# A change to a kernel

A Trainium2 kernel in raw Bass. Each change is traced through the code before it is run; then its result is given, and at the end why.

## The inputs

From the reference program:

~~~python
kernel_name = 'mk_vit_tower_d2_tok_img768_r4_fd49d6'
~~~

The reference program's inputs, by name, type and shape:

~~~text
x: float32 [8, 3, 64, 64]
L0_tok_W0: float32 [64, 48]
L0_tok_b0: float32 [64]
L0_tok_W1: float32 [64, 192]
L0_tok_b1: float32 [64]
L0_tok_W2: float32 [64, 768]
L0_tok_b2: float32 [64]
L0_tok_Wf: float32 [192, 192]
L0_tok_bf: float32 [192]
L0_tok_idx0: int32 [4096]
L0_tok_idx1: int32 [1024]
L0_tok_idx2: int32 [256]
L0_attn_w_in: float32 [576, 192]
L0_attn_w_out: float32 [192, 192]
L0_ffn_router_w: float32 [8, 192]
L0_ffn_w1: float32 [8, 192, 768]
L0_ffn_w2: float32 [8, 768, 192]
L1_attn_W_attn: float32 [192, 576]
L1_attn_b_attn: float32 [576]
L1_attn_P_q: float32 [192, 96]
L1_attn_P_k: float32 [192, 96]
L1_attn_P_v: float32 [192, 96]
L1_attn_W_back: float32 [96, 192]
L1_attn_W_proj: float32 [192, 192]
L1_attn_b_proj: float32 [192]
L1_ffn_Wr: float32 [8, 192]
L1_ffn_W1: float32 [8, 768, 192]
L1_ffn_b1: float32 [8, 768]
L1_ffn_W2: float32 [8, 192, 768]
L1_ffn_b2: float32 [8, 192]
L1_ffn_sW1: float32 [768, 192]
L1_ffn_sb1: float32 [768]
L1_ffn_sW2: float32 [192, 768]
L1_ffn_sb2: float32 [192]
~~~

## The kernel

This version passes the check below. Parts that the changes do not touch are left out, as marked.

~~~python
import concourse.bass as bass
import numpy as np
from concourse import mybir
from contextlib import ExitStack
F32 = mybir.dt.float32
BF16 = mybir.dt.bfloat16
F16 = mybir.dt.float16
I32 = mybir.dt.int32
U32 = mybir.dt.uint32
U8 = mybir.dt.uint8
ALU = mybir.AluOpType
ACT = mybir.ActivationFunctionType
AX = mybir.AxisListType
B, CH, IMG = 8, 3, 64
S, D = 256, 192
T = B * S
P = 128
# ... lines 18 to 20 left out
EMB = 64
H = 12
# ... lines 23 to 25 left out
E, FF = 8, 768
# ... lines 27 to 34 left out
    def __init__(self, eng, sem, turn=None, each=0):
        self.eng, self.sem, self.n, self.turn, self.each = eng, sem, 0, turn, each
# ... lines 37 to 42 left out
class Core:
    def __init__(self, nc, ctx):
        self.nc, self.ctx, self.sems, self.kept, self.done = nc, ctx, [], [], []
# ... lines 46 to 48 left out
        self.identb = self.sb("identb", [P, P], BF16)
# ... lines 50 to 54 left out
    def sb(self, name, shape, dt=F32, ctx=None, side="left"):
        return (ctx or self.ctx).enter_context(self.nc.sbuf_tensor(name, shape, dt, side=side))
    def ps(self, name, shape, dt=F32, ctx=None):
        return (ctx or self.ctx).enter_context(self.nc.psum_tensor(name, shape, dt))
    def sem(self, name):
        self.sems.append(self.nc.alloc_semaphore(name))
        return self.sems[-1]
    def lasting(self, name):
        self.kept.append(self.nc.alloc_semaphore(name))
# ... lines 64 to 71 left out
    def reuse_semaphores(self, last=False):
# ... lines 73 to 79 left out
    def __init__(self, c, a, tag, first, last, ctx, buffers=3, stage=None, places=None, pieces=None, early=0, shared=0):
        self.c, self.a, self.first, self.last = c, a, first, last
# ... lines 82 to 146 left out
class Pieces:
    WIDTH = (2 * FF, FC * D)
    COUNT = 2 * E
# ... lines 150 to 177 left out
        before = [m for m in range(n) if self.PLACE[m] == self.PLACE[n]]
# ... lines 179 to 246 left out
def embed(c, a, scratch, out, proj, xnT, vf, views, scale_of, weigher):
    nc = c.nc
    XS = 4096.0
    EACH = 6
    xn, xs, qk, raw, pad, magic, early, rest = views
    st, sc, top, peak, col, wi = c.stats, proj.sc, proj.top, proj.peak, proj.col, proj.wi
    with ExitStack() as s:
# ... lines 254 to 259 left out
        r0 = rest[:, T + pixels:T + pixels + 2 * B * EMB].rearrange("p (a b f) -> p a b f", a=2, b=B)
# ... lines 261 to 292 left out
        turned, kept, summed, shifted, planted, mixed, zkept, hkept, fused, measured = (
            c.sem(n) for n in ("tok_turned", "tok_kept", "tok_summed", "tok_shifted", "tok_planted", "tok_mixed",
                               "tok_zkept", "tok_hkept", "tok_fused", "tok_measured"))
        folded, wkept, sown, bkept, zset, crossed, widened, raised = (
# ... lines 297 to 320 left out
        with nc.Block(no_gpsimd_drain=True) as block:
# ... lines 322 to 505 left out
            def _(act):
# ... lines 507 to 524 left out
                def take(i, m0, m1):
                    for m in range(m0, m1):
                        n = i * EACH + m
                        act.wait_ge(multiplied, n + 1)
                        if m < 4:
                            act.activation(qk_of(i, m), po[0:DC, n % 4, :].rearrange("p (b t) -> p b t", b=4), ACT.Copy,
                                           scale=1.0 / XS).then_inc(taken, 1)
                        else:
                            act.activation(v_of(i, m - 4), pair(po[:, n % 4]), ACT.Copy, scale=1.0 / XS)\
                               .then_inc(taken, 1)
# ... lines 535 to 559 left out
                def keep(half, m, bank):
                    act.wait_ge(fused, 4 * half + m + 1)
                    act.activation(tiles[:, half, 2 * m:2 * m + 2, :], pair(bank), ACT.Copy).then_inc(hkept, 1)
# ... lines 563 to 752 left out
def attention0(c, a, scratch, out, proj, pieces, held):
# ... lines 754 to 756 left out
    with ExitStack() as s:
# ... lines 758 to 761 left out
        flat = room[:].rearrange("p b w -> p (b w)").bitcast(BF16)
# ... lines 763 to 771 left out
        with ExitStack() as s1:
# ... lines 773 to 800 left out
            NR, COUNT, LAST = 6, B * H * 2, 8
# ... lines 802 to 810 left out
            with ExitStack() as s2:
# ... lines 812 to 816 left out
                def score(pe, n, k, padded=None):
                    g, img = n % 3, k % B
                    if img < PADDED:
                        if img and padded:
                            pe.wait_ge(padded, 2 * img)
                        for qt in range(2):
                            for j in range(4):
                                r0, t0 = 32 * j, img * S
# ... lines 825 to 838 left out
                scored, read, chain, peaked, reduced, xrounded, lifted, padded, rounded, stored = (
                    c.sem(f"a0m_{n}") for n in ("scored", "read", "chain", "peaked", "reduced", "xrounded", "lifted",
                                                "padded", "rounded", "stored"))
# ... lines 842 to 947 left out
                with nc.Block(no_gpsimd_drain=True) as block:
                    @block.tensor
                    def _(pe):
# ... lines 951 to 953 left out
                        for n in range(2):
# ... lines 955 to 960 left out
                            last.then_inc(turned, 1)
# ... lines 962 to 973 left out
                    def _(act):
# ... lines 975 to 986 left out
                        act.activation(flat_lg, rc[:, 0:COUNT], ACT.Ln, scale=col["i_a"]).then_inc(logged, 1)
                    @block.vector
                    def _(dve):
# ... lines 990 to 1024 left out
                        v.tensor_reduce(top[:, 6:7], rc[:, COUNT - LAST:COUNT + 1], AX.X, ALU.max).then_inc(peaked, 1)
# ... lines 1026 to 1036 left out
                        for n in range(2):
                            dve.wait_ge(turned, n + 1)
# ... lines 1039 to 1041 left out
            with ExitStack() as s2:
# ... lines 1043 to 1047 left out
                copied = c.sem("a0c_copied")
                mxc = c.sb("a0_mxc", [P, B], F32, s2)
                pt = c.ps("a0_pt", [P, 3, 2, 2, S], F32, s2)
                pc = c.ps("a0_pc", [P, 2, 512], F32, s2)
                shifted = c.sem("a0c_shifted")
                raised, rounded, mixed = ([c.sem(f"a0c_{n}{j}") for j in range(3)]
                                          for n in ("raised", "rounded", "mixed"))
                taken = (c.sem("a0c_taken0"), c.sem("a0c_taken1"))
# ... lines 1056 to 1059 left out
                with nc.Block(no_gpsimd_drain=True) as block:
# ... lines 1061 to 1066 left out
                    def _(pe):
                        def shift(i, n):
                            j = n % 3
                            pe.wait_ge(raised[j], i * 4 + n // 3)
# ... lines 1071 to 1081 left out
                        def mix(i, n):
                            j, par = n % 3, n // 6
                            pe.wait_ge(rounded[j], i * 4 + n // 3 + 1)
                            if n % 6 == 0:
                                pe.wait_ge(copied, i * 2 + par + 1)
                                pe.wait_ge(taken[par], i)
                            for k in range(2):
                                h = 2 * (n % 6) + k
                                for qt in range(2):
                                    for kt in range(2):
                                        last = nc.tensor.matmul(
                                            pc[:, par, qt * D + h * HD0:qt * D + (h + 1) * HD0],
                                            at[:, j, k, kt, qt * P:(qt + 1) * P],
                                            vnow[:, par, kt, h * HD0:(h + 1) * HD0],
                                            start=(kt == 0), stop=(kt == 1))
                            last.then_inc(mixed[j], 1)
# ... lines 1098 to 1115 left out
                    def _(act):
                        def turn(i):
                            for n in range(12):
# ... lines 1119 to 1121 left out
                                act.activation(e[:, j], pt[:, j], ACT.Exp, scale=col["s_s"]).then_inc(raised[j], 1)
# ... lines 1123 to 1126 left out
                    def _(dve):
                        v = nc.vector
                        def take(i, par):
                            for j in range(3):
                                dve.wait_ge(mixed[j], i * 4 + 2 * par + 2)
                            v.tensor_reduce(mxc[:, bass.ds(i * 2 + par, 1)], pc[:, par, 0:2 * D], AX.X, ALU.max,
                                            apply_absolute_value=True).then_inc(measured, 1)
                            v.tensor_copy(ctx0[:, bass.ds(i * 4 + 2 * par, 2), :],
                                          pc[:, par, 0:2 * D].rearrange("p (t d) -> p t d", t=2))\
                             .then_inc(taken[par], 1)
                        def fetch(i, par):
                            v.tensor_copy(vnow[:, par], vi[:, bass.ds(i * 4 + 2 * par, 2), :]).then_inc(copied, 1)
                        def turn(i, first=False, last=False):
                            for n in range(12):
                                j = n % 3
                                dve.wait_ge(raised[j], i * 4 + n // 3 + 1)
                                dve.wait_ge(mixed[j], i * 4 + n // 3)
# ... lines 1144 to 1161 left out
                        dve.wait_ge(taken[0], B // 2)
                        dve.wait_ge(taken[1], B // 2)
# ... lines 1164 to 1169 left out
            with ExitStack() as s2:
# ... lines 1171 to 1185 left out
                pb = c.ps("a0_pb", [P, 2, 1024], BF16, s2)
# ... lines 1187 to 1190 left out
                chain, peaked, reduced, rounded, turned, kept, taken, multiplied, ykept, scaled, lifted, summed, \
                    middled, squared, spread, rooted, inverted, raised, rdone, back, added, measured, warmed = (
# ... lines 1193 to 1197 left out
                with nc.Block(no_gpsimd_drain=True) as block:
# ... lines 1199 to 1208 left out
                    def _(pe):
                        def turn_context(g):
# ... lines 1211 to 1218 left out
                            last.then_inc(turned, 1)
                        def project(g):
                            if g < 2:
                                pe.wait_ge(kept, g + 1)
                            else:
                                pe.wait_ge(taken, g - 1)
# ... lines 1225 to 1244 left out
                        for g in range(4):
                            if g < 2:
                                pe.wait_ge(rdone, 1)
                            else:
                                pe.wait_ge(raised, 3)
# ... lines 1250 to 1257 left out
                    def _(act):
                        def keep(b):
                            act.wait_ge(multiplied, b + 1)
                            act.activation(y[:, b % 2, (b // 2) * 512:(b // 2 + 1) * 512], py[:, b % 4, :],
                                           ACT.Copy).then_inc(ykept, 1)
                        act.activation(rt[:], c.ident[0:DC, 0:2], ACT.Sqrt).then_inc(warmed, 1)
                        pieces.frame(act)
                        for g in range(2):
                            act.wait_ge(turned, g + 1)
# ... lines 1267 to 1290 left out
                        act.wait_ge(inverted, 1)
                        for k in range(2):
                            act.activation(dy[:, k, EARLY:T], dy[:, k, EARLY:T], ACT.Identity, bias=magic[:, 0:1],
                                           scale=rt[:, k:k + 1]).then_inc(raised, 1)
                        act.wait_ge(raised, 2)
                        act.activation(ri[:, :, EARLY:T], dy[:, :, EARLY:T], ACT.Identity, bias=magic[:, 1:2])\
                           .then_inc(raised, 1)
# ... lines 1298 to 1300 left out
                    def _(dve):
# ... lines 1302 to 1321 left out
                        for g in range(2, 4):
                            dve.wait_ge(turned, g + 1)
                            v.tensor_copy(cT[:, :, g * 512:(g + 1) * 512],
                                          pb[0:DC, g % 2, :].rearrange("p (k t) -> p k t", k=2)).then_inc(taken, 1)
# ... lines 1326 to 1365 left out
                        v.tensor_scalar(rt[:], rs[:], col["i_r"][0:DC], None, ALU.mult).then_inc(inverted, 1)
                        dve.wait_ge(inverted, 1)
# ... lines 1368 to 1389 left out
def experts(c, a, scratch, layer, total_d, prepared=None, following=None, back=None, pieces=None):
# ... lines 1391 to 1399 left out
    NV, PARTS = 4, 3
    xn_d = scratch["xn"]
    W = 2 * FF
    with ExitStack() as s:
# ... lines 1404 to 1419 left out
        with ExitStack() as s1:
# ... lines 1421 to 1441 left out
            both = c.sb(f"{L}_both", [P, NT + 1, E], BF16, s1)
# ... lines 1443 to 1486 left out
            (spread, rooted, normed, xhigh, xlow, turned, kept_a, kept_v, stored, rsplit, scored, chain, leveled,
             raised, chosen, placed, marked, listed) = (
                c.sem(f"{L}r_{n}") for n in ("spread", "rooted", "normed", "xhigh", "xlow", "turned", "kept_a", "kept_v",
# ... lines 1490 to 1510 left out
            with nc.Block(no_gpsimd_drain=True) as block:
                @block.gpsimd
                def _(pool):
                    def split_router(pool):
# ... lines 1515 to 1519 left out
                        nc.gpsimd.tensor_copy(rwp[:, :, PARTS - 1, :], rw[:]).then_inc(rsplit, 1)
# ... lines 1521 to 1526 left out
                def _(sp):
# ... lines 1528 to 1551 left out
                    if not layer:
                        sp.dma_start(numbers, a["numbers"].rearrange("p (q m) -> p q m", m=2 * NT)).then_inc(numbered, 16)
                        sp.wait_ge(turned, 8)
# ... lines 1555 to 1574 left out
                def _(pe):
# ... lines 1576 to 1580 left out
                    for g in range(8):
# ... lines 1582 to 1588 left out
                        last.then_inc(turned, 1)
# ... lines 1590 to 1596 left out
                    last.then_inc(scored, 1)
# ... lines 1598 to 1632 left out
                def _(act):
# ... lines 1634 to 1653 left out
                    def keep(g):
                        act.wait_ge(turned, g + 1)
                        act.activation(xT[:, :, g * S:(g + 1) * S],
                                       ptx[:, g % 4, 0:3 * S].rearrange("p (k t) -> p k t", k=3), ACT.Copy)\
                           .then_inc(kept_a, 1)
# ... lines 1659 to 1683 left out
                    else:
                        act.wait_ge(leveled, 1)
                        act.activation(ex[:], lg[:], ACT.Exp, scale=1.0 / XS).then_inc(raised, 1)
                    act.wait_ge(leveled, 2)
                    act.activation(gate[:, :, 1], gate[:, :, 0], ACT.Exp, scale=1.0 / XS).then_inc(raised, 1)
# ... lines 1689 to 1707 left out
                def _(dve):
# ... lines 1709 to 1733 left out
                    def keep(g):
                        dve.wait_ge(turned, g + 1)
                        v.tensor_copy(xT[:, :, g * S:(g + 1) * S],
                                      ptx[:, g % 4, 0:3 * S].rearrange("p (k t) -> p k t", k=3)).then_inc(kept_v, 1)
# ... lines 1738 to 1743 left out
                    def split_router():
# ... lines 1745 to 1748 left out
                        v.tensor_copy(rwp[:, :, PARTS - 1, :], rw[:]).then_inc(rsplit, 1)
# ... lines 1750 to 1773 left out
                    def gates_of():
                        dve.wait_ge(raised, 1 if layer else 2)
# ... lines 1776 to 1782 left out
                        flat = gates[:].rearrange("p k t -> p (k t)")
# ... lines 1784 to 1794 left out
                    dve.wait_ge(scored, 1)
# ... lines 1796 to 1807 left out
                    v.tensor_tensor(both[:, 0:NT, :], oh[:, 0], oh[:, 1], ALU.add).then_inc(chosen, 1)
# ... lines 1809 to 1909 left out
        with ExitStack() as s1:
# ... lines 1911 to 1931 left out
            with nc.Block(no_gpsimd_drain=True) as block:
# ... lines 1933 to 1970 left out
                def _(pe):
# ... lines 1972 to 2034 left out
                    def bounded(i, u):
# ... lines 2036 to 2171 left out
        self.py = c.ps("sh_py", [P, 2, 512], F32, ctx)
# ... lines 2173 to 2282 left out
class Halves:
    WIDTH = (2 * FF, FC * D)
    COUNT, FRONT, RAW, PARTS = 2 * E, 7, 4, 3
    def __init__(self, c, a, scratch, ctx):
# ... lines 2287 to 2290 left out
        self.put = [c.sem(f"hv_put{i}") for i in range(self.PARTS)]
# ... lines 2292 to 2303 left out
    def high(self, act, n):
        raw, parts, scale = self.tiles(n)
        act.wait_ge(self.fetched[n % self.RAW], 16 * (n // self.RAW + 1))
        if n >= self.PARTS:
            self.wait_put(act, n - self.PARTS)
# ... lines 2309 to 2317 left out
    def store(self, sp, n):
        sp.wait_ge(self.lowered, n + 1)
        sp.dma_start(self.scratch["w2h" if n % 2 else "w1h"][n // 2].rearrange("p (r w) -> p r w", r=2),
                     self.tiles(n)[1]).then_inc(self.put[n % self.PARTS], 16)
    def wait_put(self, eng, n):
        eng.wait_ge(self.put[n % self.PARTS], 16 * (n // self.PARTS + 1))
class Folded:
    PARTS = 3
    KS = PARTS * HD1
    def __init__(self, c, a, ctx):
        self.c, self.a = c, a
        self.wa = c.sb("a1_wa", [DC, 2, 3, D + 1], F32, ctx)
        self.pm = c.sb("a1_pm", [DC, 2, 3, DK], F32, ctx)
        self.wb = c.sb("a1_wb", [DC, 2, DK], F32, ctx)
# ... lines 2332 to 2345 stand in the diff
            self.c.sem(f"a1f_{n}") for n in ("loaded", "cleared", "folded", "peaked", "reduced", "scaled", "back",
                                             "high", "low", "copied", "chain"))
# ... lines 2348 to 2354 stand in the diff
        rows = DC + m
        src = self.wc1[0:rows, part, m, 0:2 * DK].rearrange("p (h d) -> p h d", h=2 * H)
        return src.unsqueeze(2).to_broadcast([rows, 2 * H, self.PARTS, HD1])
    def triple(self, part, m):
        return self.wch[0:DC + m, part, m, :, :, 0:self.KS].rearrange("p r h (c d) -> p (r h) c d", c=self.PARTS)
    def clear(self, pool):
        pool.memset(self.wch, 0.0).then_inc(self.cleared, 1)
    def fold(self, pe, pq):
        pe.wait_ge(self.loaded, self.COUNT)
# ... lines 2364 to 2375 left out
    def high(self, act, pq):
# ... lines 2377 to 2383 left out
        for m in range(2):
            act.wait_ge(self.whigh, m + 1)
            act.activation(self.triple(0, m), self.copies(0, m), ACT.Copy).then_inc(self.copied, 1)
        act.wait_ge(self.wfolded, 1)
        act.wait_ge(self.copied, 4)
# ... lines 2389 to 2392 left out
    def low(self, dve, pq):
# ... lines 2394 to 2411 left out
        link(v.tensor_scalar(self.mask[:], self.mask[:], wscale, wscale, ALU.mult, ALU.mult))
# ... lines 2413 to 2417 left out
        for m in range(2):
            dve.wait_ge(self.wlow, m + 1)
            v.tensor_copy(self.triple(1, m), self.copies(1, m)).then_inc(self.copied, 1)
        dve.wait_ge(self.copied, 4)
def attention1(c, a, scratch, weights, back):
    nc = c.nc
    PARTS = 3
    KS = PARTS * HD1
    VW = HD1 + 1
    COLS = 4 * 32
    XS, DOWN, ROW = 4096.0, 2.0 ** -22, float(2 ** 15)
# ... lines 2429 to 2434 stand in the diff
        cx = c.sb("a1_cx", [P, NT, H, HD1], F32, s)
        halves = Halves(c, a, scratch, s)
        def columns_of(t, h):
            first = h // 4 * COLS + h % 4 * 32
            return vv[:, t, first:first + 32]
# ... lines 2440 to 2442 left out
        with ExitStack() as s1:
            qs = c.sb("a1_qs", [P, GROUPS, T], F16, s1)
            ks = c.sb("a1_ks", [P, GROUPS, T], F16, s1)
            with ExitStack() as s2:
# ... lines 2447 to 2460 left out
                EACH = 2 * GROUPS + 1
# ... lines 2462 to 2465 left out
                with nc.Block(no_gpsimd_drain=True) as block:
# ... lines 2467 to 2488 left out
                    def _(pe):
                        def turn_rows(g):
# ... lines 2491 to 2498 left out
                            last.then_inc(turned, 1)
# ... lines 2500 to 2544 left out
                    def _(act):
# ... lines 2546 to 2549 left out
                        def x_high(g):
                            act.wait_ge(turned, g + 1)
# ... lines 2552 to 2554 left out
                        def take(i, z0=0, z1=EACH):
                            for z in range(z0, z1):
                                n = i * EACH + z
                                act.wait_ge(multiplied, n + 1)
                                if z < 2 * GROUPS:
                                    r, u = z // GROUPS, scores_before(n)
                                    if u >= 3:
                                        act.wait_ge(kept, u - 2)
                                    act.activation(him[:, u % 3, :], pq[:, n % 4, :], ACT.Identity,
                                                   bias=rowc[:, 2 + r:3 + r], scale=rowc[:, r:r + 1])\
                                       .then_inc(masked, 1)
                                    if z % 3 == 2 and 2 * i + z // 3 < Halves.FRONT:
                                        halves.scale(act, 2 * i + z // 3)
                                    elif z % 3 == 0 and 2 * i + z // 3 < Halves.FRONT:
                                        halves.high(act, 2 * i + z // 3)
                                else:
                                    act.wait_ge(cleared, 3)
                                    src = pq[:, n % 4, 0:4 * DK].rearrange("p (t u j d) -> p t u j d", t=4, u=GROUPS, j=4)
                                    for u in range(GROUPS):
                                        last = act.activation(own(4 * i, 4 * i + 4, 0, HD1)[:, :, u], src[:, :, u],
                                                              ACT.Identity, scale=vscale)
                                    last.then_inc(vkept, 1)
# ... lines 2577 to 2596 left out
                    def _(dve):
# ... lines 2598 to 2622 left out
                        def take(i, z0=0, z1=2 * GROUPS):
                            for z in range(z0, z1):
                                n = i * EACH + z
                                r, g, u = z // GROUPS, z % GROUPS, scores_before(n)
                                dve.wait_ge(masked, u + 1)
                                v.scalar_tensor_tensor((qs, ks)[r][:, g, i * 512:(i + 1) * 512], pq[:, n % 4, :],
                                                       DOWN, him[:, u % 3, :], ALU.mult, ALU.subtract)\
                                 .then_inc(kept, 1)
# ... lines 2631 to 2657 left out
            with ExitStack() as s2:
                neg = c.sb("a1_neg", [P, B, 2, H], F32, s2)
                parts = c.sb("a1_parts", [P, B, 2, 4, PARTS, GROUPS], F16, s2)
                rows = c.sb("a1_rows", [PARTS * H, T], F16, s2)
# ... lines 2662 to 2669 left out
                def take_rows(sp, part):
                    t0, t1 = (img * S for img in SPANS[part])
                    sp.wait_ge(moved, 16 * (part + 1))
                    for j in range(4):
                        n = j * PARTS * GROUPS
                        sp.dma_start(qs[32 * j + KS:32 * j + KS + PARTS, :, t0:t1],
                                     rows_d[n:n + PARTS * GROUPS, t0:t1].rearrange("(r g) t -> r g t", r=PARTS))\
# ... lines 2677 to 2684 stand in the diff
                        c.sem(f"a1m_{n}") for n in ("scored", "chain", "split", "turned", "kept", "pchain", "warm"))
                    read = (c.sem("a1m_read0"), c.sem("a1m_read1"))
                    LAST = [GROUPS * img1 - 1 for _, img1 in SPANS]
                    HOMES = (1 - LAST[0] % 2, 0)
                    def bank(part):
                        img0, img1 = SPANS[part]
                        return pa[0:PARTS * H, HOMES[part]].rearrange("r a b -> r (a b)").bitcast(F16)[
                            :, 0:(img1 - img0) * S]
                    with nc.Block(no_gpsimd_drain=True) as block:
# ... lines 2694 to 2717 left out
                        def _(act):
                            for n in range(Halves.FRONT, Halves.COUNT):
                                halves.high(act, n)
                                halves.scale(act, n)
                                if n == Halves.COUNT - 4:
                                    t0, t1 = (img * S for img in SPANS[0])
                                    act.wait_ge(turned, 1)
# ... lines 2725 to 2730 left out
                        def _(pool):
                            for n in range(Halves.FRONT - 1, Halves.COUNT):
                                if n == Halves.COUNT - 5:
# ... lines 2734 to 2736 left out
                        def _(pe):
                            def score(n):
# ... lines 2739 to 2742 left out
                                for qt in range(2):
                                    for hh in range(4):
                                        r0, at0 = 32 * hh, img * S
                                        nc.tensor.matmul(pa[:, j, hh, qt * P:(1 + 2 * qt) * P],
                                                         qs[r0:r0 + KS, g, at0 + qt * P:at0 + (qt + 1) * P],
# ... lines 2748 to 2754 stand in the diff
                                img0, img1 = SPANS[part]
                                pe.wait_ge(split, part + 1)
                                if part == 0:
                                    pe.wait_ge(read[HOMES[0]], (LAST[0] + 3) // 2 + 1)
                                for k, t in enumerate(range(2 * img0, 2 * img1)):
# ... lines 2760 to 2762 left out
                                last.then_inc(turned, 1)
# ... lines 2764 to 2769 left out
                        def _(dve):
                            v = nc.vector
                            link = Chain(dve, chain).link
                            def maxima(n):
                                j, img, g = n % 2, n // GROUPS, n % GROUPS
                                dve.wait_ge(scored, n + 1)
# ... lines 2776 to 2780 left out
                            def keep_maxima(part):
                                t0, t1 = (img * S for img in SPANS[part])
                                dve.wait_ge(turned, part + 1)
# ... lines 2784 to 2789 left out
                            dve.wait_ge(kept, 2)
                HG = 3
                UNITS = H // HG
                e = c.sb("a1_e", [P, 4, HG, 3 * P], F32, s2)
                flat = c.sb("a1_flat", [P, 2, S], F32, s2)
# ... lines 2795 to 2802 stand in the diff
                    def _(sp):
                        put_rows(sp, 1)
                        take_rows(sp, 1)
                    @block.tensor
                    def _(pe):
                        def score(n):
                            j, img = n % 2, n // UNITS
                            at0 = img * S
                            if n % UNITS == 0 and img in (0, LATE):
                                pe.wait_ge(sent[0 if img == 0 else 1], 16 * 4)
                            pe.wait_ge(raised[j], n // 2)
                            for kt in range(2):
# ... lines 2815 to 2831 stand in the diff
                                for hh in range(HG):
                                    h = HG * (n % UNITS) + hh
                                    r0 = 32 * (h % 4)
                                    last = nc.tensor.matmul(pc[r0:r0 + 32, img % 2, 0, kt * P:S],
                                                            columns_of(2 * img + kt, h),
                                                            e[:, n % 4, hh, 2 * kt * P:(2 + kt) * P],
                                                            start=(kt == 0 and h < 4), stop=(kt == 1 and h >= H - 4))
                            last.then_inc(mixed, 1)
                        def turn_context(img):
                            pe.wait_ge(copied, img + 1)
                            for t in range(2):
                                last = nc.tensor.transpose(pc[:, img % 2, 1, t * P:(t + 1) * P],
                                                           flat[:, img % 2, t * P:(t + 1) * P], c.ident[:])
                            last.then_inc(turned, 1)
                        score(0)
                        score(1)
# ... lines 2848 to 2856 stand in the diff
                        scale = act.alloc_register("a1_scale")
                        act.reg_load(scale, sscale[0:1, :].bitcast(I32))
                        for n in range(UNITS * B):
                            act.wait_ge(scored, n + 1)
                            if n >= 4:
                                act.wait_ge(mixed, n - 3)
                            act.activation(e[:, n % 4], pb[:, n % 2, :, 0:3 * P], ACT.Exp, scale=scale)\
                               .then_inc(raised[n % 2], 1)
# ... lines 2865 to 2874 stand in the diff
                            for t in range(2):
                                last = v.reciprocal(inv[:, j, t], rows_of[:, t, :, :, HD1])
                            last.then_inc(inverted, 1)
                            dve.wait_ge(inverted, img + 1)
                            for t in range(2):
                                v.tensor_tensor(cx[:, 2 * img + t].rearrange("p (u j) d -> p j u d", j=4),
# ... lines 2881 to 2886 stand in the diff
            pt = c.ps("a1_ptt", [P, 4, 512], F32, s1)
            py = c.ps("a1_py", [P, 4, 512], F32, s1)
            turned, kept, multiplied, added, oneset, measured = (
                c.sem(f"a1o_{n}") for n in ("turned", "kept", "multiplied", "added", "oneset", "measured"))
            c.retire()
            with nc.Block(no_gpsimd_drain=True) as block:
                @block.tensor
                def _(pe):
                    for g in range(4):
# ... lines 2896 to 2899 left out
                        last.then_inc(turned, 1)
# ... lines 2901 to 2908 left out
                def _(act):
                    for g in range(4):
                        act.wait_ge(turned, g + 1)
# ... lines 2912 to 2926 left out
def program(nc, a, out, scratch):
    with ExitStack() as ctx:
# ... lines 2929 to 2936 left out
        with ExitStack() as held:
            weights = Folded(c, a, held)
# ... lines 2939 to 2943 left out
        c.reuse_semaphores(last=True)
# ... lines 2945 to 2954 left out
def layout(i):
    bfloat16 = np.dtype("bfloat16")
# ... lines 2957 to 2999 left out
    firsts = np.concatenate([np.arange(big), big + np.arange(small) // 2])
    seconds = np.concatenate([np.full(big, 99), small - 1 - np.arange(small)])
    f["iota"] = np.broadcast_to(np.stack([firsts, seconds]).astype(np.float32), (P, 2, big + small))
    f["empty"] = (T + np.arange(P)[:, None] + P * (np.arange(cols) % 2)).astype(np.float32)
    f["iota16"] = np.broadcast_to(np.arange(P), (P, P)).astype(np.float16)
    f["numbers"] = np.broadcast_to(np.arange(P)[None, :, None], (P, P, 2 * NT)).astype(np.float16).reshape(P, P * 2 * NT)
    f["names"] = (np.tile(np.arange(NT) * P, 2)[None] + np.arange(P)[:, None] - T // 2).astype(np.float16)
    f["tri"] = np.triu(np.ones((P, P)), 1).astype(bfloat16)
    f["one"] = np.ones((P, P), bfloat16)
    wa = np.concatenate([i["L1_attn_W_attn"], i["L1_attn_b_attn"][None]], 0)
    f["wa"] = wa.T.reshape(3, 2, DC, D + 1).transpose(2, 1, 0, 3)
    pm = np.stack([i["L1_attn_P_q"], i["L1_attn_P_k"], i["L1_attn_P_v"]], 1)
    f["pm"] = pm.reshape(2, DC, 3, DK).transpose(1, 0, 2, 3)
    f["wb"] = i["L1_attn_W_back"].T.reshape(2, DC, DK).transpose(1, 0, 2)
# ... lines 3014 to 3020 stand in the diff
    rowc[:, 1] = (row // HD1 == 1) * 2.0 ** -22
    rowc[:, 3] = (row // HD1 == 3) * -(2.0 ** 15)
    f["rowc"] = rowc
    return {k: np.ascontiguousarray(v) for k, v in f.items()}
OUT_SHAPE = (T + 2 * P, D)
SCRATCH = {"rows": ((36, T), F16), "qk": ((2 * D, T), BF16), "qk0": ((2 * D, PADDED * S), F32), "xn": ((T + 2 * P, 2 * D), F16), "h": ((T + 2 * P, D), F32),
           "w1h": ((E, P, 4 * FF), F16), "w2h": ((E, P, 2 * FC * D), F16)}
def kernel(**inputs):
# ... lines 3029 to 3031 left out
    arrays = {f"in_{k}": v for k, v in layout({k: np.asarray(v) for k, v in inputs.items()}).items()}
# ... lines 3033 to 3039 left out
~~~

## The check

Each version is built for the chip and then run in the instruction-level simulator with its race detector on. The run must end, and the outputs must be finite and agree with the reference within bounds. A version can fail by a data race, a semaphore race, a deadlock, NaN or inf, wrong values, a read of memory that it has not written, or a refusal by the build. The simulator fills memory that was never written with NaN and refuses most reads of bytes that still belong to an earlier tile.

## Change 1, to the kernel above

~~~diff
--- before.py
+++ after.py
@@ -2332,14 +2332,15 @@
         self.wp = c.sb("a1_wp", [DC, 2, D], F32, ctx)
         self.wo = c.sb("a1_wo", [DK + 1, D], F32, ctx)
         self.rowc = c.sb("a1_rowc", [P, 4], F32, ctx)
-        self.mask = c.sb("a1_mask", [P, 2, P], BF16, ctx)
+        self.mask = c.sb("a1_mask", [P, P], BF16, ctx)
+        self.bound = c.sb("a1_bound", [P, P], F32, ctx)
         self.room = c.sb("a1_room", [P, 8 * H * 32 + 12 * DK], F16, ctx)
         self.wch = self.room[0:DC + 1, 0:8 * H * 32].rearrange("p (w k r h d) -> p w k r h d", w=2, k=2, r=2, h=H)
         self.wc1 = self.room[0:DC + 1, 8 * H * 32:].rearrange("p (w k d) -> p w k d", w=2, k=2)
         self.top = c.sb("a1_top", [P, 3], F32, ctx)
         wsc = c.sb("a1_wsc", [P, 4], F32, ctx)
         self.wscale, self.wunscale, self.vscale, self.sscale = (wsc[:, i:i + 1] for i in range(4))
-    COUNT = 16 * 7
+    COUNT = 16 * 8
     def signals(self):
         (self.loaded, self.cleared, self.folded, self.wpeaked, self.wreduced, self.wscaled, self.wfolded, self.whigh,
          self.wlow, self.copied, self.chain) = (
@@ -2348,7 +2349,7 @@
     def load(self, sp):
         a = self.a
         for dst, name in ((self.wa, "wa"), (self.pm, "pm"), (self.wb, "wb"), (self.wp, "wp"), (self.rowc, "rowc"),
-                          (self.mask, "mask")):
+                          (self.mask, "mask"), (self.bound, "bound")):
             sp.dma_start(dst[:], a[name]).then_inc(self.loaded, 16)
         sp.dma_start(self.wo[DK:DK + 1, :], a["bproj"]).then_inc(self.loaded, 16)
     def copies(self, part, m):
@@ -2429,6 +2430,7 @@
     PRODUCTS = ((0, 0), (0, 1), (1, 0))
     GROUPS = H // 4
     wo, rowc, mask, wch, wc1 = weights.wo, weights.rowc, weights.mask, weights.wch, weights.wc1
+    bound = weights.bound
     vscale, sscale = weights.vscale, weights.sscale
     with ExitStack() as s:
         vv = c.sb("a1_vv", [P, NT, GROUPS * (COLS + VW)], F32, s)
@@ -2677,8 +2679,7 @@
                           .then_inc(sent[part], 16)
                 def diagonal(bank):
                     return bank.rearrange("p (x c) -> p x c", c=S)[:, :, 0:P]
-                def both(major):
-                    return mask[:, major:major + 1, :].to_broadcast([P, 2, P])
+                masks = mask[:].unsqueeze(1).to_broadcast([P, 2, P])
                 with ExitStack() as s3:
                     pa = c.ps("a1_pa", [P, 2, 4, 512], F32, s3)
                     scored, chain, split, turned, kept, pchain, warm = (
@@ -2748,7 +2749,7 @@
                                                          ks[r0:r0 + KS, g, at0:at0 + P * (qt + 1)],
                                                          start=(qt == 0), stop=False)
                                 for hh in range(4):
-                                    last = nc.tensor.matmul(diagonal(pa[:, j, hh]), c.identb[:], both(0),
+                                    last = nc.tensor.matmul(diagonal(pa[:, j, hh]), c.identb[:], masks,
                                                             start=False, stop=True)
                                 last.then_inc(scored, 1)
                             def turn_maxima(part):
@@ -2795,8 +2796,8 @@
                 inv = c.sb("a1_inv", [P, 2, 2, 4, GROUPS], F32, s2)
                 pb = c.ps("a1_pb", [P, 2, HG, 512], F32, s2)
                 pc = c.ps("a1_pc", [P, 2, 2, S], F32, s2)
-                scored, mixed, copied, turned, inverted, taken = (
-                    c.sem(f"a1c_{n}") for n in ("scored", "mixed", "copied", "turned", "inverted", "taken"))
+                scored, bounded, mixed, copied, turned, inverted, taken = (
+                    c.sem(f"a1c_{n}") for n in ("scored", "bounded", "mixed", "copied", "turned", "inverted", "taken"))
                 raised = (c.sem("a1c_raised0"), c.sem("a1c_raised1"))
                 with nc.Block(no_gpsimd_drain=True) as block:
                     @block.sync
@@ -2815,17 +2816,14 @@
                                 for hh in range(HG):
                                     h = HG * (n % UNITS) + hh
                                     r0, g = 32 * (h % 4), h // 4
-                                    nc.tensor.matmul(pb[:, j, hh, 2 * kt * P:(2 + kt) * P],
-                                                     ks[r0:r0 + KS + PARTS, g, at0 + kt * P:at0 + (kt + 1) * P],
-                                                     qs[r0:r0 + KS + PARTS, g, at0 + kt * P:at0 + S],
-                                                     start=(kt == 0), stop=False)
-                            for hh in range(HG):
-                                last = nc.tensor.matmul(diagonal(pb[:, j, hh]), c.identb[:], both(1),
-                                                        start=False, stop=True)
+                                    last = nc.tensor.matmul(pb[:, j, hh, 2 * kt * P:(2 + kt) * P],
+                                                            ks[r0:r0 + KS + PARTS, g, at0 + kt * P:at0 + (kt + 1) * P],
+                                                            qs[r0:r0 + KS + PARTS, g, at0 + kt * P:at0 + S],
+                                                            start=True, stop=True)
                             last.then_inc(scored, 1)
                         def mix(n):
                             img = n // UNITS
-                            pe.wait_ge(raised[n % 2], n // 2 + 1)
+                            pe.wait_ge(bounded, n + 1)
                             if n % UNITS == 0 and img >= 2:
                                 pe.wait_ge(taken, 2 * (img - 1))
                             for kt in range(2):
@@ -2848,9 +2846,11 @@
                         for n in range(UNITS * B):
                             if n + 2 < UNITS * B:
                                 score(n + 2)
-                            mix(n)
-                            if n % UNITS == 0 and n > 0:
+                            if n > 0:
+                                mix(n - 1)
+                            if n % UNITS == 1 and n > UNITS:
                                 turn_context(n // UNITS - 1)
+                        mix(UNITS * B - 1)
                         turn_context(B - 1)
                     @block.scalar
                     def _(act):
@@ -2865,10 +2865,16 @@
                     @block.vector
                     def _(dve):
                         v = nc.vector
-                        for img in range(B):
+                        bounds = bound[:].unsqueeze(1).unsqueeze(1).to_broadcast([P, HG, 2, P])
+                        def forbid(n):
+                            own_block = e[:, n % 4].rearrange("p h (x c) -> p h x c", c=P)[:, :, 0:3:2]
+                            dve.wait_ge(raised[n % 2], n // 2 + 1)
+                            v.tensor_tensor(own_block, own_block, bounds, ALU.min).then_inc(bounded, 1)
+                        def keep(img):
+                            dve.wait_ge(mixed, UNITS * (img + 1))
+                            v.tensor_copy(flat[:, img % 2, :], pc[:, img % 2, 0, :]).then_inc(copied, 1)
+                        def take(img):
                             j = img % 2
-                            dve.wait_ge(mixed, UNITS * (img + 1))
-                            v.tensor_copy(flat[:, j, :], pc[:, j, 0, :]).then_inc(copied, 1)
                             dve.wait_ge(turned, img + 1)
                             rows_of = pc[:, j, 1, :].rearrange("p (t j x) -> p t j x", t=2, j=4)[:, :, :, 0:GROUPS * VW]\
                                 .rearrange("p t j (u d) -> p t j u d", u=GROUPS)
@@ -2881,6 +2887,14 @@
                                                 rows_of[:, t, :, :, 0:HD1],
                                                 inv[:, j, t].unsqueeze(3).to_broadcast([P, 4, GROUPS, HD1]),
                                                 ALU.mult).then_inc(taken, 1)
+                        for n in range(UNITS * B):
+                            forbid(n)
+                            if n % UNITS == 1 and n > UNITS:
+                                keep(n // UNITS - 1)
+                            if n % UNITS == 3 and n > UNITS:
+                                take(n // UNITS - 1)
+                        keep(B - 1)
+                        take(B - 1)
                         dve.wait_ge(taken, 2 * B)
         with ExitStack() as s1:
             cT = c.sb("a1_cT", [DK + 1, T], F32, s1)
@@ -3014,7 +3028,8 @@
     f["wp"] = i["L1_attn_W_proj"].reshape(2, DC, D).transpose(1, 0, 2)
     f["bproj"] = i["L1_attn_b_proj"][None]
     future = np.triu(np.full((P, P), -1e4 * HD1 ** 0.5 * 2.0 ** -20), 1)
-    f["mask"] = np.stack([future, future.T], 1).astype(bfloat16)
+    f["mask"] = future.astype(bfloat16)
+    f["bound"] = np.where(future.T < 0, 0.0, np.finfo(np.float32).max).astype(np.float32)
     row = np.arange(P) % 32
     rowc = np.zeros((P, 4), np.float32)
     rowc[:, 0] = (row // HD1 == 2) * 2.0 ** -22
~~~

### Trace

1. Hunks in order.
- `mask` shrinks to [P, P] BF16; new `bound` [P, P] F32; `COUNT` 112 to 128.
- `load` gains a DMA into `bound` on `loaded`.
- `attention1` names `bound`; `both(major)` becomes `masks`, a [P, 2, P] broadcast, used in the first `score`.
- New semaphore `bounded`.
- Second `score`: mask matmuls into `pb` removed, matmuls become `start=True, stop=True`.
- `mix` waits on `bounded` instead of `raised`.
- PE loop: `mix` and `turn_context` delayed by one trip.
- DVE: new `forbid(n)`, a min on `e` after the Exp; the loop splits into `keep` and `take`.
- `layout`: `mask` is `future`; `bound` is 0 where `future.T < 0`, else float max.

2. Constants: H = 12, HG = 3, UNITS = 4, B = 8, so n runs 0..31. `load` now issues 7 + 1 = 8 DMAs, 8 × 16 = 128 = `COUNT`. `fold` waits for the full count. `bound` is first read several blocks later, and adds 512 bytes per partition while `mask` loses 256.

3. `masks` equals the old `both(0)`: `future` repeated twice. The in-place scaling `self.mask[:]` works on the new shape. The maxima in `neg` remain maxima over permitted keys only.

4. PSUM flags in `pb`. `pb[:, j, hh]` is 512 fp32, one bank. kt = 0 writes columns 0:256, kt = 1 writes 256:384. The second `start=True` clears bits but not data, as the Trainium skill's page "PSUM — Partial Sum Buffer" states, and nothing accumulates afterwards. The Exp reads 0:384, all written. The removed mask loop held no waits; `scored` now rides the last score matmul, and matmuls finish in program order.

5. Row tiles. In `score`, `r0 = 32 * (h % 4)` differs per hh, each into its own bank. For one bank, kt = 0 and kt = 1 share `r0`. `pb[:, j]` is reused by `score(n+2)` after `pe.wait_ge(raised[j], n // 2)`, that is after Exp(n). No two row tiles meet in one bank unordered.

6. `forbid` operands: `e[:, n % 4]` is [P, 3, 384], viewed [P, 3, 3, 128], sliced to x = 0 and 2: [P, 3, 2, 128]. Columns 0:128 (keys 0-127, queries 0-127) and 256:384 (keys 128-255, queries 128-255) are the diagonal blocks, matching `diagonal`. `bounds` is [P, 3, 2, 128] F32 in SBUF from partition 0. Partition is key, column is query; `future.T < 0` where key > query, the forbidden side.

7. Ordering on `e`. Exp(n) increments `raised[n % 2]` to n // 2 + 1; `forbid(n)` waits for that. `mix(n)` waits `bounded` ≥ n + 1. Exp(n+4) rewrites the slot after `act.wait_ge(mixed, n - 3)`, which for n + 4 is n + 1: mix(n) done, itself after forbid(n). Consecutive `forbid` calls use different slots; forbid(n+4) follows Exp(n+4). Every access to a slot is chained.

8. PE order: score(0), score(1); trip 0: score(2); trip 1: score(3), mix(0); trip 5: score(7), mix(4), turn_context(0); trip 29: score(31), mix(28), turn_context(6); trips 30, 31: mix(29), mix(30); then mix(31), turn_context(7). DVE order: forbid(0..5), keep(0), forbid(6), forbid(7), take(0), forbid(8), forbid(9), keep(1), ..., forbid(29), keep(6), forbid(30), forbid(31), take(6), keep(7), take(7).

9. Is there a cycle? score(7) needs `raised[1]` ≥ 3, Exp(5), which needs `mixed` ≥ 2, met at trip 2. mix(4) needs forbid(4), reachable. turn_context(0) needs keep(0), behind forbid(5) (Exp(5) done) and `mixed` ≥ 4 (trip 4). take(0) follows forbid(7): Exp(7) needs score(7) and `mixed` ≥ 4; `turned` ≥ 1 comes at trip 5. mix(8) at trip 9 waits `taken` ≥ 2 from take(0), reachable. At the tail mix(28) waits `taken` ≥ 12 from take(5), after forbid(27); mix(31) needs forbid(31), ahead of take(6). All waits are reachable; `taken` ends at 16.

10. `pc` banks: `pc[:, j]` is 2 × 256 fp32, one bank per image parity. keep(img) reads it after mix(4img+3). turn_context(img) writes after `copied`. take(img) reads after `turned`. mix of img+2 writes after `taken` ≥ 2(img+1). mix of img+1 uses the other bank. turn_context(img) clears bits only in bank img % 2, whose group is closed. `flat[:, j]` is rewritten by keep(img+2) after take(img) waited on `turned` ≥ img + 1 on the same queue. `inv[:, j]` is rewritten in take(img+2), after its `turned` wait, which follows mix(4(img+2)) and so `taken`. No collision.

11. Semaphores: `bounded` has one incrementer, DVE, in FIFO order, 32 increments. `taken` increments twice per take; the waits are at even counts. Each wait is met by one definite increment.

12. Values. Before, the mask was added in PSUM, so the Exp saw a large negative number at forbidden positions. Now the Exp sees raw shifted scores there. The extra `PARTS` rows of `qs` carry the shift built from `neg`, the maximum over permitted keys (step 3). A forbidden score may exceed that maximum, so the argument is positive. Can it overflow? fp32 Exp overflows above about 88.7 after `scale=sscale`. The old mask, -1e4 × sqrt(HD1) before scaling, amounts to -1e4 in logits; that bounds nothing about real logits. Query 0 has one permitted key, so the gap is the difference of two logits. The input draw and the normalisation lines are left out. A gap of 88 needs logits of far larger spread than a projection through 192 features and low-rank factors gives at ordinary weight scales.

13. If an inf arose, min(inf, 0) gives 0 in `forbid`, so the output stays finite, but inf would stand in `e` on the way. At permitted positions min(x, float max) = x, with x ≤ about 1. At forbidden positions the result is exactly 0; before it was exp(about -1e4), also 0. Results agree with the passing version when the Exp stays finite.

14. `v.tensor_tensor(own_block, own_block, bounds, ALU.min)` is exactly in place, fp32, two SBUF inputs in the same start quadrant, three free dims, with zero steps on `bounds` as `inv` already broadcasts. Its DVE neighbours `keep` and `take` touch `flat`, `inv`, `cx`, `pc`, none shared with `e`.

15. Weighing. No race, cycle or illegal operand follows from the printed lines. The riskiest new access is `forbid`'s rewrite of `e` between ACT and PE, closed by `dve.wait_ge(raised[n % 2], n // 2 + 1)`, `pe.wait_ge(bounded, n + 1)` and `act.wait_ge(mixed, n - 3)`. The open risk is an inf from the unmasked Exp, possible only with a logit gap above 88, then a space refusal from 256 added bytes. The version is expected to pass.

Verdict before the run: it passes the check (chance of passing: 75 in 100).

### Result

The version produced NaN or inf.

~~~text
NonfiniteError: dt.float32@a1_pb_set:[[3072, 128], [512, 3], [1, 384]]_acted has 1 nonfinite elements, 0.0006781684027777778%
~~~

## Trying a fix

The message reports one nonfinite element of 128 × 3 × 384 = 147456 in the activation of a view of `a1_pb`, which is the Exp of one unit. Step 12 named this overflow and dismissed it as unlikely. The change removed the mask matmuls from the second `score`, so the Exp sees raw forbidden scores. Their shift comes from maxima over permitted keys only, so a forbidden argument can exceed about 88.7. The min in `forbid` comes after that Exp and cannot prevent its inf. The repair must bound forbidden scores before the Exp whatever the logits are. A maximum over all keys could instead underflow every permitted term. Keeping the DVE min but moving it onto `pb` leaves the mask matmuls out. Its forbidden bound must then be a large negative finite score instead of 0.

~~~diff
--- before.py
+++ after.py
@@ -2824,5 +2824,5 @@
                         def mix(n):
                             img = n // UNITS
-                            pe.wait_ge(bounded, n + 1)
+                            pe.wait_ge(raised[n % 2], n // 2 + 1)
                             if n % UNITS == 0 and img >= 2:
                                 pe.wait_ge(taken, 2 * (img - 1))
@@ -2858,5 +2858,5 @@
                         act.reg_load(scale, sscale[0:1, :].bitcast(I32))
                         for n in range(UNITS * B):
-                            act.wait_ge(scored, n + 1)
+                            act.wait_ge(bounded, n + 1)
                             if n >= 4:
                                 act.wait_ge(mixed, n - 3)
@@ -2868,6 +2868,6 @@
                         bounds = bound[:].unsqueeze(1).unsqueeze(1).to_broadcast([P, HG, 2, P])
                         def forbid(n):
-                            own_block = e[:, n % 4].rearrange("p h (x c) -> p h x c", c=P)[:, :, 0:3:2]
-                            dve.wait_ge(raised[n % 2], n // 2 + 1)
+                            own_block = pb[:, n % 2].rearrange("p h (x c) -> p h x c", c=S)[:, :, :, 0:P]
+                            dve.wait_ge(scored, n + 1)
                             v.tensor_tensor(own_block, own_block, bounds, ALU.min).then_inc(bounded, 1)
                         def keep(img):
@@ -3030,5 +3030,5 @@
     future = np.triu(np.full((P, P), -1e4 * HD1 ** 0.5 * 2.0 ** -20), 1)
     f["mask"] = future.astype(bfloat16)
-    f["bound"] = np.where(future.T < 0, 0.0, np.finfo(np.float32).max).astype(np.float32)
+    f["bound"] = np.where(future.T < 0, -1e30, np.finfo(np.float32).max).astype(np.float32)
     row = np.arange(P) % 32
     rowc = np.zeros((P, 4), np.float32)
~~~

Each unit now runs `score`, `forbid`, Exp, `mix`, chained by `scored`, `bounded` and `raised`. `score(n + 2)` rewrites `pb` only after Exp(n), which follows `forbid(n)`. Score(n) never waits for forbid(n), and `keep` and `take` stay behind units already issued, so no cycle appears. Forbidden terms become Exp of a huge negative number, which is 0. The remaining risks are the left-out value of `sscale`, which could overflow -1e30 only if extreme, and the in-place PSUM view. No space total changes. Chance of passing: 88 in 100.

The patched version passed the check.

The run confirms that bounding forbidden scores in `pb` before the Exp removes the nonfinite value; the patched version was not run on a chip. It cures the fault and keeps the mask matmuls out. It gives up the overlap of Exp(n) with DVE work queued ahead of `forbid(n)`: `act.wait_ge(bounded, n + 1)` puts that Exp behind it. The left-out `sscale` caused no failure with -1e30 here. The printed lines show no second such place.

## Why change 1 failed

The deciding rule comes from the check and the message: a nonfinite result of an activation fails where it is produced, before a later `ALU.min` can replace it. Before the change, the matmul `diagonal(pb[:, j, hh]), c.identb[:], both(1)` added the large negative mask in PSUM ahead of the Exp.

By the code, `bound` was 0 at such a position and the min replaced the value before `mix` read it, so likely only the checker objects; on a chip this was not run.

The trace in hindsight. Step 12 found the mechanism and then dismissed it: "A gap of 88 needs logits of far larger spread than a projection ... gives at ordinary weight scales." The weight and input scales were assumed, though the same step noted that the input draw is left out. The question should have stayed open.

The printed code showed that the mask matmul was the only bound on the Exp argument at future keys, and that every trip exposes 3 × 2 × 8128 = 48768 such positions, over 32 trips. Step 13 correctly said "inf would stand in `e` on the way", which the check counts as a failure. Step 15 named the inf as the open risk and still expected a pass.

Step 12's "amounts to -1e4 in logits" skips `2.0 ** -20` and the `wscale` factors and is unverified. The counts in steps 2 and 8 to 11 recount correctly. The space refusal of step 15 did not occur. The patched version keeps a DVE min, on `pb` ahead of the Exp and with -1e30 as its bound; it does not run the min on `e`. The place after the Exp was the fault.

To carry over. When a causal mask moves from before an Exp to after it, check what the subtracted maximum covers. If it covers permitted keys only, the Exp argument at masked positions has no bound in the code, and a later min does not stop the check from rejecting the inf.
